# A change to a kernel

A Trainium2 kernel in raw Bass. Each change is traced through the code before it is run; then its result is given, and at the end why.

## The inputs

From the reference program:

~~~python
kernel_name = 'mk_adj_preln_d2_adj_r2_2c888b'
_drawn_inputs = setup_inputs
def setup_inputs(seed: int=0):
    np.random.seed(seed)
    _w = jnp.asarray
    def _rec_inputs():
        import jax
        import jax.numpy as jnp
        _gk = jax.random.key(seed)
        x = -0.001003 + 1 * jax.random.normal(jax.random.fold_in(_gk, 1), (6144, 128), jnp.float32)
        _a = jax.random.bernoulli(jax.random.fold_in(_gk, 2), 0.000325521, (6144, 6144))
        adj = _a.astype(jnp.int32)
        return (x, adj)
    x, adj = _rec_inputs()
    def _L0_gnn_setup():
        import jax, jax.numpy as jnp
        import numpy as np
        M = 6144
        N = 6144
        D = 128
        TEMPERATURE = 0.07
        NEG_PAD = jnp.float32(-2 ** 32 + 1)
        key = jax.random.key(seed)
        k1, k2, k3, k4 = jax.random.split(key, 4)
        xx_anchor = jax.random.normal(k1, (M, D), dtype=jnp.float32)
        inp = jax.random.normal(k2, (N, D), dtype=jnp.float32)
        adj = (jax.random.uniform(k3, (M, N)) < 0.002).astype(jnp.int32)
        limit = jnp.sqrt(6.0 / (D + D)).astype(jnp.float32)
        weight = jax.random.uniform(k4, (D, D), minval=-limit, maxval=limit, dtype=jnp.float32)
        return {'xx_anchor': xx_anchor, 'input': inp, 'adj': adj, 'weight': weight}
    _L0_gnn_all = _L0_gnn_setup()
    _L0_gnn_in = {k: v for k, v in _L0_gnn_all.items() if k in ('input', 'weight')}
    del _L0_gnn_all
    def _L1_gnn_setup():
        import jax, jax.numpy as jnp
        import numpy as np
        N = 4096
        IN = 128
        OUT = 128
        THR = 0.0001
        ALPHA = 0.2
        NEG = -1000000000.0
        key = jax.random.key(seed)
        k1, k2, k3, k4 = jax.random.split(key, 4)
        inp = jax.random.normal(k1, (N, IN), jnp.float32)
        W = jax.random.normal(k2, (IN, OUT), jnp.float32) * (1.414 * np.sqrt(2.0 / (IN + OUT)))
        a = jax.random.normal(k3, (2 * OUT, 1), jnp.float32) * (1.414 * np.sqrt(2.0 / (2 * OUT + 1)))
        adj = jax.random.randint(k4, (N, N), 0, 2, jnp.int32)
        return {'input': inp, 'W': W, 'a': a, 'adj': adj, 'M': N}
    _L1_gnn_all = _L1_gnn_setup()
    _L1_gnn_in = {k: v for k, v in _L1_gnn_all.items() if k in ('W', 'a')}
    del _L1_gnn_all
    return {'x': x, 'adj': adj, 'L0_gnn_input': _L0_gnn_in['input'], 'L0_gnn_weight': _L0_gnn_in['weight'], 'L1_gnn_W': _L1_gnn_in['W'], 'L1_gnn_a': _L1_gnn_in['a']}
def setup_inputs(seed=0):
    import zlib
    import numpy as np
    out = dict(_drawn_inputs(seed))
    spreads = {}
    factors = {}
    for name, (base, spread) in spreads.items():
        noise = np.random.default_rng([zlib.crc32(name.encode()), seed]).standard_normal(out[name].shape)
        drawn = base * np.exp(spread * noise) if base else spread * noise
        out[name] = jnp.asarray(drawn.astype(out[name].dtype))
    for name, factor in factors.items():
        out[name] = (out[name] * factor).astype(out[name].dtype)
    return out
~~~

## The kernel

This version passes the check below. Parts that the changes do not touch are left out, as marked.

~~~python
import concourse.bass as bass
from concourse import mybir
import itertools
from contextlib import ExitStack
F32 = mybir.dt.float32
BF16 = mybir.dt.bfloat16
I32 = mybir.dt.int32
U32 = mybir.dt.uint32
U8 = mybir.dt.uint8
F8 = mybir.dt.float8e4
ALU = mybir.AluOpType
ACT = mybir.ActivationFunctionType
AX = mybir.AxisListType.X
P = 128
EPS = 1e-5
TEMPERATURE = 0.07
NEG_PAD = float(-2 ** 32 + 1)
NEG = -1000000000.0
THR = 0.0001
ALPHA = 0.2
RSQRT_SEED = float(0x5F3759DF)
LIMIT = 0
class Chain:
    def __init__(self, eng, sem):
        self.eng, self.sem, self.n = eng, sem, 0
    def __call__(self, ins):
        self.n += 1
        ins.then_inc(self.sem, 1)
        self.eng.wait_ge(self.sem, self.n)
    def step(self):
        self.n += 1
        self.eng.sem_inc(self.sem, 1)
        self.eng.wait_ge(self.sem, self.n)
    def reset(self):
        self.eng.sem_clear(self.sem)
        self.n = 0
def rsqrt(nc, link, y, var, tmp, half):
    link(nc.vector.tensor_scalar(half, var, 0.5, None, ALU.mult))
    link(nc.vector.tensor_scalar(y.bitcast(I32), var.bitcast(I32), -0.5, RSQRT_SEED, ALU.mult, ALU.add))
    for _ in range(4):
        link(nc.vector.tensor_tensor(tmp, y, y, ALU.mult))
        link(nc.vector.tensor_tensor(tmp, tmp, half, ALU.mult))
        link(nc.vector.tensor_scalar(tmp, tmp, -1.0, 1.5, ALU.mult, ALU.add))
        link(nc.vector.tensor_tensor(y, y, tmp, ALU.mult))
def dense_path(nc, x, adj, inp, w0, w1, a, out, out_stored, stored):
    N, D = x.shape
    T = N // P
    C = 512
    NC = N // C
    Q = C // P
    x_v = x.rearrange("(t p) d -> p t d", p=P)
    inp_v = inp.rearrange("(t p) d -> p t d", p=P)
    out_v = out.rearrange("(t p) d -> p t d", p=P)
    a_v = a.rearrange("(k d) o -> d (k o)", k=2)
    with ExitStack() as ctx:
        def sb(name, shape, dt=F32):
            return ctx.enter_context(nc.sbuf_tensor("d_" + name, shape, dt))
        def sem(name):
            return ctx.enter_context(nc.semaphore("d_" + name))
        x_all = sb("x_all", [P, T, D])
        key_in = sb("key_in", [P, D])
        values = sb("values", [P, T, D])
        keys_t = sb("keys_t", [P, N])
        col_valid = sb("col_valid", [P, N], U8)
        adj_sb = sb("adj", [P, N], I32)
        mask = sb("mask", [P, N], U8)
        scores = sb("scores", [P, N])
        w_sb = sb("w", [P, 2, D])
        a_sb = sb("a", [P, 2])
        a_dst_b = sb("a_dst_b", [P, P])
        ones = sb("ones", [P, P])
        ident = sb("ident", [P, P])
        zero_c = sb("zero_c", [P, 1])
        stats = sb("stats", [P, 6])
        mv = sb("mv", [P, 2])
        rstd = sb("rstd", [P, 1])
        nt1 = sb("nt1", [P, 1])
        nt2 = sb("nt2", [P, 1])
        shift = sb("shift", [P, 1])
        hid = sb("hid", [P, D])
        hid_t = sb("hid_t", [P, P])
        proj_t = sb("proj_t", [P, P])
        src_all = sb("src_all", [P, T])
        dst_c = sb("dst_c", [P, P])
        leak = sb("leak", [P, 2, C])
        row_max = sb("row_max", [P, 1])
        row_sum = sb("row_sum", [P, 1])
        recip = sb("recip", [P, 1])
        top = sb("top", [P, 1])
        n_valid = sb("n_valid", [P, 1])
        factor = sb("factor", [P, 1])
        z = sb("z", [P, D])
        zneg = sb("zneg", [P, D])
        p_t = sb("p_t", [P, 2, C])
        def pb(name):
            return ctx.enter_context(nc.psum_tensor("d_" + name, [P, C], F32))
        sc_ps = [pb("sc0"), pb("sc1")]
        tp_ps = [pb("tp0"), pb("tp1")]
        out_ps = pb("out_ps")
        sm_ps = pb("sm_ps")
        loaded, chain = sem("loaded"), sem("chain")
        ident_z, ident_r, ones_r = sem("ident_z"), sem("ident_r"), sem("ones_r")
        bcast_r = sem("bcast_r")
        with nc.Block() as block:
            @block.sync
            def _(sp):
                sp.wait_ge(out_stored, stored)
                sp.dma_start(x_all[:], x_v).then_inc(loaded, 16)
                sp.dma_start(values[:], inp_v).then_inc(loaded, 16)
                sp.dma_start(w_sb[:, 0, :], w0).then_inc(loaded, 16)
                sp.dma_start(w_sb[:, 1, :], w1).then_inc(loaded, 16)
                sp.dma_start(a_sb[:], a_v, allow_slow_non_contiguous=True).then_inc(loaded, 16)
                sp.wait_ge(loaded, 80)
            @block.gpsimd
            def _(pool):
                pool.memset(ident[:], 0.0).then_inc(ident_z, 1)
                pool.memset(ones[:], 1.0).then_inc(ones_r, 1)
                pool.memset(zero_c[:], 0.0)
                pool.wait_ge(ident_z, 1)
                pool.affine_select(out=ident[:], in_=ident[:], compare_op=ALU.not_equal, fill=1.0, base=0,
                                   pattern=[[-1, P]], channel_multiplier=1).then_inc(ident_r, 1)
            @block.vector
            def _(dve):
                dve.wait_ge(loaded, 80)
                dve.wait_ge(ones_r, 1)
                nc.vector.tensor_scalar(a_dst_b[:], ones[:], a_sb[:, 1:2], None, ALU.mult).then_inc(bcast_r, 1)
            @block.scalar
            def _(act):
                act.wait_ge(ident_r, 1)
            @block.tensor
            def _(pe):
                pe.wait_ge(ident_r, 1)
        def layer_norm_relu(link, xt):
            link(nc.vector.bn_stats(stats[:], xt))
            link(nc.vector.bn_aggr(mv[:], stats[:]))
            link(nc.vector.tensor_scalar(mv[:, 1:2], mv[:, 1:2], EPS, None, ALU.add))
            rsqrt(nc, link, rstd[:], mv[:, 1:2], nt1[:], nt2[:])
            link(nc.vector.tensor_scalar(hid[:], xt, mv[:, 0:1], rstd[:], ALU.subtract, ALU.mult))
            return nc.vector.tensor_scalar(hid[:], hid[:], 0.0, None, ALU.max)
        with nc.Block() as block:
            key_loaded, key_turned, key_kept = sem("key_loaded"), sem("key_turned"), sem("key_kept")
            @block.sync
            def _(sp):
                sp.sem_inc(key_turned, 1)
                with sp.Fori(0, T) as t:
                    sp.wait_ge(key_turned, t + 1)
                    sp.dma_start(key_in[:], inp_v[:, t, :]).then_inc(key_loaded, 16)
            @block.tensor
            def _(pe):
                pe.wait_ge(ident_r, 1)
                pe.sem_inc(key_kept, 1)
                with pe.Fori(0, T) as t:
                    pe.wait_ge(key_loaded, t * 16 + 16)
                    pe.wait_ge(key_kept, t + 1)
                    nc.tensor.transpose(tp_ps[0][:, 0:P], key_in[:], ident[:]).then_inc(key_turned, 1)
            @block.scalar
            def _(act):
                with act.Fori(0, T) as t:
                    act.wait_ge(key_turned, t + 2)
                    nc.scalar.copy(keys_t[:, bass.ds(t * P, P)], tp_ps[0][:, 0:P]).then_inc(key_kept, 1)
        def attention(layer):
            def lsem(name):
                return sem(f"{name}{layer}")
            adj_loaded, adj_used = lsem("adj_loaded"), lsem("adj_used")
            hid_r, hid_turned, hid_kept = lsem("hid_r"), lsem("hid_turned"), lsem("hid_kept")
            proj_r, proj_kept = lsem("proj_r"), lsem("proj_kept")
            score_r, score_used = lsem("score_r"), lsem("score_used")
            filled, centred, exp_r, weights_r = lsem("filled"), lsem("centred"), lsem("exp_r"), lsem("weights_r")
            turned, turned_kept, mixed = lsem("turned"), lsem("turned_kept"), lsem("mixed")
            pool_step = lsem("pool_step")
            z_r, e_r, row_done = lsem("z_r"), lsem("e_r"), lsem("row_done")
            with nc.Block() as block:
                @block.sync
                def _(sp):
                    sp.sem_inc(adj_used, 1)
                    with sp.Fori(0, T) as t:
                        sp.wait_ge(adj_used, t + 1)
                        sp.dma_start(adj_sb[:], adj[bass.ds(t * P, P), :]).then_inc(adj_loaded, 16)
                @block.gpsimd
                def _(pool):
                    pool.sem_inc(mixed, 1)
                    with pool.Fori(0, T) as t:
                        pool.wait_ge(mixed, t + 1)
                        pool.sem_inc(pool_step, 1)
                        pool.wait_ge(pool_step, 1)
                        pool.memset(scores[:], NEG if layer else NEG_PAD).then_inc(filled, 1)
                        pool.sem_clear(pool_step)
                @block.vector
                def _(dve):
                    link = Chain(dve, chain)
                    with dve.Fori(0, T) as t:
                        xt = x_all[:, t, :]
                        if layer == 0:
                            layer_norm_relu(link, xt).then_inc(hid_r, 1)
                        dve.wait_ge(adj_loaded, t * 16 + 16)
                        if layer == 0:
                            link(nc.vector.tensor_scalar(mask[:], adj_sb[:], 0.0, None, ALU.is_gt))
                        else:
                            link(nc.vector.scalar_tensor_tensor(mask[:], adj_sb[:], 0.0, col_valid[:],
                                                                ALU.is_gt, ALU.mult, accum_out=n_valid[:]))
                        dve.sem_inc(adj_used, 1)
                        dve.wait_ge(filled, t + 1)
                        for c in range(NC):
                            cs = slice(c * C, (c + 1) * C)
                            if layer == 0:
                                dve.wait_ge(score_r, t * NC + (c + 1))
                                link.step()
                                s_new = sc_ps[c % 2][:]
                            else:
                                s_new = leak[:, c % 2, :]
                                link(nc.vector.tensor_scalar(s_new, keys_t[:, cs], src_now[:], None, ALU.add)
                                     if c else nc.vector.tensor_copy(src_now[:], src_all[:, bass.ds(t, 1)]))
                                if c == 0:
                                    link(nc.vector.tensor_scalar(s_new, keys_t[:, cs], src_now[:], None, ALU.add))
                                link(nc.vector.scalar_tensor_tensor(s_new, s_new, ALPHA, s_new, ALU.mult, ALU.max))
                            last = nc.vector.copy_predicated(scores[:, cs], mask[:, cs], s_new)
                            if layer == 0:
                                last.then_inc(score_used, 1)
                        if layer == 0:
                            dve.wait_ge(score_used, t * NC + NC)
                        else:
                            link(last)
                        link(nc.vector.reduce_max(row_max[:], scores[:], AX))
                        nc.vector.tensor_scalar(scores[:], scores[:], row_max[:], None,
                                                ALU.subtract).then_inc(centred, 1)
                        dve.wait_ge(exp_r, t + 1)
                        last = nc.vector.reciprocal(recip[:], row_sum[:])
                        link(last)
                        if layer:
                            link(nc.vector.tensor_scalar(scores[:], scores[:], recip[:], None, ALU.mult))
                            link(nc.vector.tensor_tensor(scores[:], scores[:], mask[:], ALU.mult))
                            link(nc.vector.reduce_max(top[:], scores[:], AX))
                            link(nc.vector.scalar_tensor_tensor(factor[:], top[:], THR, n_valid[:], ALU.is_gt, ALU.mult))
                            link(nc.vector.scalar_tensor_tensor(scores[:], scores[:], THR, scores[:],
                                                                ALU.is_ge, ALU.mult))
                            dve.sem_inc(weights_r, 1)
                        dve.wait_ge(mixed, t + 2)
                        if layer == 0:
                            link(nc.vector.scalar_tensor_tensor(xt, out_ps[:, 0:D], recip[:], xt, ALU.mult, ALU.add))
                        else:
                            link(nc.vector.scalar_tensor_tensor(z[:], out_ps[:, 0:D], factor[:], values[:, t, :],
                                                                ALU.mult, ALU.add))
                            nc.vector.tensor_scalar(zneg[:], z[:], 0.0, None, ALU.min).then_inc(z_r, 1)
                            link(nc.vector.tensor_scalar(z[:], z[:], 0.0, -1.0, ALU.max, ALU.add))
                            dve.wait_ge(e_r, t + 1)
                            link(nc.vector.tensor_tensor(z[:], z[:], zneg[:], ALU.add))
                            link(nc.vector.tensor_tensor(xt, xt, z[:], ALU.add))
                        dve.sem_inc(row_done, 1)
                        link.reset()
                @block.scalar
                def _(act):
                    with act.Fori(0, T) as t:
                        if layer == 0:
                            act.wait_ge(hid_turned, t + 1)
                            nc.scalar.copy(hid_t[:], sm_ps[:, 0:P]).then_inc(hid_kept, 1)
                            act.wait_ge(proj_r, t + 1)
                            nc.scalar.copy(proj_t[:], sm_ps[:, P:2 * P]).then_inc(proj_kept, 1)
                        act.wait_ge(centred, t + 1)
                        nc.scalar.activation(scores[:], scores[:], ACT.Exp, bias=zero_c[:],
                                             scale=1.0 if layer else 1.0 / TEMPERATURE,
                                             accum_out=row_sum[:]).then_inc(exp_r, 1)
                        for c in range(NC):
                            act.wait_ge(turned, t * NC + (c + 1))
                            nc.scalar.copy(p_t[:, c % 2, :], tp_ps[c % 2][:]).then_inc(turned_kept, 1)
                        if layer:
                            act.wait_ge(z_r, t + 1)
                            nc.scalar.activation(zneg[:], zneg[:], ACT.Exp, bias=zero_c[:], scale=1.0).then_inc(e_r, 1)
                @block.tensor
                def _(pe):
                    def mix(c):
                        for q in range(Q):
                            k = c * Q + q
                            last = nc.tensor.matmul(out_ps[:, 0:D], p_t[:, c % 2, q * P:(q + 1) * P], values[:, k, :],
                                                    start=(k == 0), stop=(k == T - 1))
                        return last
                    pe.sem_inc(row_done, 1)
                    with pe.Fori(0, T) as t:
                        if layer == 0:
                            pe.wait_ge(hid_r, t + 1)
                            nc.tensor.transpose(sm_ps[:, 0:P], hid[:], ident[:]).then_inc(hid_turned, 1)
                            pe.wait_ge(hid_kept, t + 1)
                            nc.tensor.matmul(sm_ps[:, P:2 * P], w_sb[:, 0, :], hid_t[:],
                                             start=True, stop=True).then_inc(proj_r, 1)
                            pe.wait_ge(proj_kept, t + 1)
                            for c in range(NC):
                                if c >= 2:
                                    pe.wait_ge(score_used, t * NC + (c - 1))
                                nc.tensor.matmul(sc_ps[c % 2][:], proj_t[:], keys_t[:, c * C:(c + 1) * C],
                                                 start=True, stop=True).then_inc(score_r, 1)
                            pe.wait_ge(exp_r, t + 1)
                        else:
                            pe.wait_ge(weights_r, t + 1)
                        pe.wait_ge(row_done, t + 1)
                        for c in range(NC):
                            if c >= 2:
                                pe.wait_ge(turned_kept, t * NC + (c - 1))
                            for q in range(Q):
                                k = c * Q + q
                                last = nc.tensor.transpose(tp_ps[c % 2][:, q * P:(q + 1) * P],
                                                           scores[:, k * P:(k + 1) * P], ident[:])
                            last.then_inc(turned, 1)
                            if c:
                                pe.wait_ge(turned_kept, t * NC + c)
                                mix(c - 1).then_inc(mixed_part, 1)
                        pe.wait_ge(turned_kept, t * NC + NC)
                        mix(NC - 1).then_inc(mixed, 1)
        mixed_part = sem("mixed_part")
        src_now = sb("src_now", [P, 1])
        attention(0)
        hid_r, hid_turned, hid_kept = sem("hid_r"), sem("hid_turned"), sem("hid_kept")
        both_r, both_kept, parts_r, parts_kept = sem("both_r"), sem("both_kept"), sem("parts_r"), sem("parts_kept")
        valid_kept = sem("valid_kept")
        with nc.Block() as block:
            @block.vector
            def _(dve):
                link = Chain(dve, chain)
                with dve.Fori(0, T) as t:
                    layer_norm_relu(link, x_all[:, t, :]).then_inc(hid_r, 1)
                    dve.wait_ge(parts_r, t + 1)
                    link(nc.vector.tensor_scalar(col_valid[:, bass.ds(t * P, P)], out_ps[:, 0:P], 0.0, None,
                                                 ALU.not_equal))
                    dve.sem_inc(valid_kept, 1)
                    link.reset()
            @block.tensor
            def _(pe):
                pe.wait_ge(bcast_r, 1)
                pe.sem_inc(valid_kept, 1)
                with pe.Fori(0, T) as t:
                    pe.wait_ge(hid_r, t + 1)
                    nc.tensor.transpose(tp_ps[0][:, 0:P], hid[:], ident[:]).then_inc(hid_turned, 1)
                    pe.wait_ge(hid_kept, t + 1)
                    nc.tensor.matmul(tp_ps[1][:, 0:P], hid_t[:], w_sb[:, 1, :], start=True, stop=True)
                    nc.tensor.matmul(tp_ps[1][:, P:2 * P], w_sb[:, 1, :], hid_t[:], start=True,
                                     stop=True).then_inc(both_r, 1)
                    pe.wait_ge(both_kept, 2 * t + 2)
                    pe.wait_ge(valid_kept, t + 1)
                    nc.tensor.matmul(sm_ps[:, 0:P], a_dst_b[:], proj_t[:], start=True, stop=True)
                    nc.tensor.matmul(out_ps[:, 0:P], ones[:], proj_t[:], start=True, stop=True)
                    nc.tensor.matmul(sm_ps[:, 2 * P:2 * P + 1], proj_t[:], a_sb[:, 0:1], start=True,
                                     stop=True).then_inc(parts_r, 1)
            @block.scalar
            def _(act):
                with act.Fori(0, T) as t:
                    act.wait_ge(hid_turned, t + 1)
                    nc.scalar.copy(hid_t[:], tp_ps[0][:, 0:P]).then_inc(hid_kept, 1)
                    act.wait_ge(both_r, t + 1)
                    nc.scalar.copy(values[:, t, :], tp_ps[1][:, 0:P]).then_inc(both_kept, 1)
                    nc.scalar.copy(proj_t[:], tp_ps[1][:, P:2 * P]).then_inc(both_kept, 1)
                    act.wait_ge(parts_r, t + 1)
                    nc.scalar.copy(keys_t[:, bass.ds(t * P, P)], sm_ps[:, 0:P]).then_inc(parts_kept, 1)
                    nc.scalar.copy(src_all[:, bass.ds(t, 1)], sm_ps[:, 2 * P:2 * P + 1]).then_inc(parts_kept, 1)
                    act.wait_ge(parts_kept, 2 * t + 2)
        attention(1)
        stored = sem("stored")
        with nc.Block() as block:
            @block.sync
            def _(sp):
                sp.dma_start(out_v, x_all[:]).then_inc(stored, 16)
                sp.wait_ge(stored, 16)
def fast_path(nc, x, adj, inp, w0, w1, a, out, overflow, out_stored):
    N, D = x.shape
    T = N // P
    B = 4
    SIZES = [B] * (T // B)
    PART = 16
    INP_AT = [8, 12, 16]
    NB = len(SIZES)
    FROM = [sum(SIZES[:b]) for b in range(NB)]
    FOLD = 512
    BLOCKS = N // FOLD
    G = 3
    THIRD = N // G
    TB = THIRD // FOLD
    RING = 5
    SIGNS = 4
    QUARTERS = 4
    NKEY = QUARTERS * 8
    LEVELS = 3
    SLOTS = 16
    BG = B * G
    LW = 2 * SLOTS + 1
    LP = LW + 1
    REC = D + 3
    BIAS_E = 127
    FAR = 1e30
    KEY_BITS = 9
    SMALL = 448
    PIECES = 3
    RW = PIECES * SLOTS
    GAP = 512.0
    Q = 8
    NQ = T // Q
    QG = Q * G
    PK = 3 * PIECES + 1
    BY_ACT = 9
    inp_v = inp.rearrange("(p t) d -> p t d", p=P)
    a_v = a.rearrange("(k d) o -> d (k o)", k=2)
    tables = [nc.dram_tensor(f"table{g}", [THIRD, REC], F32, kind="Internal").ap() for g in range(G)]
    def rows_of(tensor, b, start=0):
        t0, size = FROM[b] - start, SIZES[b]
        return tensor[t0 * P:(t0 + size) * P, :].rearrange("(p j) d -> p j d", j=size)
    def table_of(b):
        g = FROM[b] * P // THIRD
        return rows_of(tables[g], b, g * THIRD // P)
    def last_of(g):
        return max(b for b in range(NB) if FROM[b] * P < (g + 1) * THIRD)
    ctx = ExitStack()
    with ctx:
        def sb(name, shape, dt=F32):
            return ctx.enter_context(nc.sbuf_tensor(name, shape, dt))
        def sem(name):
            return ctx.enter_context(nc.semaphore(name))
        def bank(name):
            return ctx.enter_context(nc.psum_tensor(name, [P, 512], F32))
# ... lines 415 to 423 left out
        def E(g, first, count):
            if g == 0:
                return E0[:, first:first + count, :]
            at = first * REC if g == 2 else at_E1 + (first - Q) * REC if first >= Q else at_early + first * REC
            return arena[:, at:at + count * REC].rearrange("p (t c) -> p t c", c=REC)
# ... lines 429 to 459 left out
        X = sb("X", [P, 2, BG, D])
# ... lines 461 to 518 left out
        K = [bank("K0"), bank("K1")]
        SA, SB = bank("SA"), bank("SB")
        G0, G1 = bank("G0"), bank("G1")
        W0, W1 = bank("W0"), bank("W1")
        def spread_bank(t):
            return [G0, G1, W0, G0][t]
        def one_hot_bank(k):
            return [G1, G0][k % 2]
# ... lines 527 to 553 left out
        def tiles(b):
            return bass.ds(FROM[b], SIZES[b])
        def edges(b):
            return bass.ds(FROM[b] * G, SIZES[b] * G)
        def wait(eng, s, value):
            if value > 0:
                eng.wait_ge(s, value)
        def x_of(b):
            return X_late if b == NB - 1 else X[:, b % 2]
        def att_of(b):
            return {NB - 2: K[1], NB - 1: K[0]}.get(b, W1)
        p_e = SB[:, 288:288 + BG]
        def shares_of(i):
            return S3[i % 2][:, 256:256 + QG]
        def h_bank(b):
            return W0 if b == NB - 1 else W1
        def small_of(b):
            return SA[:, SMALL:SMALL + 3 * SIZES[b]]
        def cols(bank_, b):
            return bank_[:, 0:SIZES[b] * D].rearrange("p (b m) -> p b m", m=D)
        def quads(bank_):
            return bank_[:].rearrange("p (b m) -> p b m", b=B)
        X_flat = X[:].rearrange("p q e d -> p (q e d)")
        def late(start):
            return X_flat[:, start:start + B * D].rearrange("p (b d) -> p b d", d=D)
# ... lines 579 to 581 left out
        SEL = QG * RW
# ... lines 583 to 598 left out
        RPARTS = [sum((SIZES[k] * G + 3) // 4 for k in range(b)) for b in range(NB + 1)]
        def parts_of(b):
            return RPARTS[b + 1] - RPARTS[b]
# ... lines 602 to 606 left out
        def halves(j):
            return [b for b in range(NB) if FROM[b] // B == j]
        def rows4(j):
            return bass.ds(j * B, B)
        def rows8(i):
            return bass.ds(i * Q, Q)
        def edges8(i):
            return bass.ds(i * QG, QG)
        with nc.Block() as block:
            @block.sync
            def _(sp):
                def store(b):
                    sp.wait_ge(rec_r, b + 1)
                    sp.dma_start(table_of(b), hs[:, b % 2, 0:SIZES[b], :]).then_inc(table_stored[b % 2], 16)
                for n in range(NB):
                    for u in range(SIZES[n]):
                        for third in range(G):
                            load = (FROM[n] + u) * G + third
                            wait(sp, signed, load - RING + 1)
                            sp.dma_start(ring[:, load % RING, :],
                                         rows_of(adj, n)[:, u, third * THIRD:(third + 1) * THIRD]
                                         ).then_inc(adj_loaded[load % RING], 16)
                            if load == RING - 1:
                                sp.dma_start(w_sb[:, 0, :], w0).then_inc(w_loaded, 16)
                                sp.dma_start(w_sb[:, 1, :], w1).then_inc(w_loaded, 16)
                                sp.dma_start(a_sb[:, 0:2], a_v, allow_slow_non_contiguous=True).then_inc(w_loaded, 16)
                            if load == 1:
                                full = (NB - 2) * B
                                sp.dma_start(x_all[:, 0:full, :].rearrange("p (b j) d -> p b j d", j=B),
                                             x[0:full * P, :].rearrange("(b p j) d -> p b j d", p=P, j=B)
                                             ).then_inc(x_loaded, 16)
                                for b in (NB - 2, NB - 1):
                                    sp.dma_start(x_all[:, tiles(b), :], rows_of(x, b)).then_inc(x_loaded, 16)
                            if n >= 4 and u * G + third == 9 and n - 4 != last_of(1):
                                store(n - 4)
                            if load in INP_AT:
                                part = bass.ds(INP_AT.index(load) * PART, PART)
                                sp.dma_start(inp_sb[:, part, :], inp_v[:, part, :]).then_inc(inp_loaded, 16)
                for b in range(NB - 4, NB):
                    store(b)
                for q in range(2):
                    sp.wait_ge(table_stored[q], 16 * len(range(q, NB, 2)))
                def own(j):
                    for b in halves(j):
                        at = FROM[b] - j * B
                        sp.dma_start(hs[:, j % 2, at:at + SIZES[b], :], table_of(b)).then_inc(h2_r[j % 2], 16)
                own(0)
                own(1)
                for j in range(T // B + 1):
                    if j + 2 < T // B:
                        sp.wait_ge(own_r, j + 1)
                        own(j + 2)
                    if j >= 1:
                        sp.wait_ge(out_r, j)
                        for b in halves(j - 1):
                            sp.dma_start(rows_of(out, b), x_all[:, tiles(b), :]).then_inc(out_stored, 16)
            @block.gpsimd
            def _(pool):
# ... lines 665 to 719 left out
                def records(g, first, last):
                    for t in range(first, last):
                        pool.indirect_dma_start(
                            out=E(g, t, 1)[:, 0, :], out_offset=None, in_=tables[g],
                            in_offset=bass.IndirectOffsetOnAxis(ap=idx_near[:, t, g:g + 1], axis=0)
                        ).then_inc(E_r[g][t // Q], 16)
                def third_stored(g):
                    for q in range(2):
                        pool.wait_ge(table_stored[q], 16 * len(range(q, last_of(g) + 1, 2)))
# ... lines 729 to 767 left out
                def convert(n, c):
                    load = FROM[n] * G + c
                    act.wait_ge(adj_loaded[load % RING], (load // RING + 1) * 16)
                    wait(act, folded, load - SIGNS + 1)
                    nc.scalar.activation(sign[:, load % SIGNS, :], ring[:, load % RING, :], ACT.Sign, bias=half_c[:],
                                         scale=1.0, saturate=False).then_inc(signed, 1)
# ... lines 774 to 781 left out
                def keep_turned_x(b):
                    act.wait_ge(hx_turned, b + 1)
                    wait(act, g_made, b)
                    nc.scalar.copy(hx_t[:, 0:SIZES[b]], cols(W0, b)).then_inc(hx_kept, 1)
                def keep_high(b):
                    act.wait_ge(g_made, b + 1)
                    wait(act, spread_r, FROM[b])
                    nc.scalar.copy(g3[:, 0, 0:SIZES[b]], cols(W0, b)).then_inc(g_high, 1)
                def keep_R(b):
                    for i in range(0, SIZES[b] * G, 4):
                        width = min(4, SIZES[b] * G - i)
                        act.wait_ge(R_made, RPARTS[b] + i // 4 + 1)
                        nc.scalar.copy(R_all[:, bass.ds(FROM[b] * G + i, width), :],
                                       one_hot_bank(i // 4)[:, 0:width * P].rearrange("p (e r) -> p e r", r=P),
                                       saturate=False).then_inc(R_r, 1)
                def keep_RT(b):
                    for i in range(0, SIZES[b] * G, 4):
                        width = min(4, SIZES[b] * G - i)
                        act.wait_ge(RT_made, RPARTS[b] + i // 4 + 1)
                        nc.scalar.copy(RT_all[:, bass.ds(FROM[b] * G + i, width), :],
                                       one_hot_bank(parts_of(b) + i // 4)[:, 0:width * P].rearrange("p (e r) -> p e r", r=P),
                                       saturate=False).then_inc(RT_r, 1)
                def keep_h(b):
                    act.wait_ge(h_r, b + 1)
                    wait(act, table_stored[b % 2], 16 * (b // 2))
                    nc.scalar.copy(hs[:, b % 2, 0:SIZES[b], 0:D], cols(h_bank(b), b)).then_inc(h_kept, 1)
                def store(b):
                    act.wait_ge(rec_r, b + 1)
                    act.dma_start(table_of(b), hs[:, b % 2, 0:SIZES[b], :]).then_inc(table_stored[b % 2], 16)
                def exponent(b):
                    act.wait_ge(centred, b + 1)
                    nc.scalar.activation(ex[:, 0:SIZES[b]], sc[:, 0:SIZES[b]], ACT.Exp, bias=zero_c[:],
                                         scale=1.0 / TEMPERATURE).then_inc(ex_r, 1)
                def exponent_of_edges(b):
                    act.wait_ge(d_r, b + 1)
                    nc.scalar.activation(x_e[:, 0:SIZES[b] * G], d_e[:, 0:SIZES[b] * G], ACT.Exp, bias=zero_c[:],
                                         scale=1.0 / TEMPERATURE).then_inc(exp_e_r, 1)
                def hidden(b):
                    act.wait_ge(ln_r, b + 1)
                    wait(act, hid_turned, b)
                    for t in range(SIZES[b]):
                        last = nc.scalar.activation(hid[:, t, :], x_all[:, FROM[b] + t, :], ACT.Relu,
                                                    bias=shift[:, t:t + 1], scale=rstd[:, t:t + 1])
                    last.then_inc(hid_r, 1)
                def keep_turned(b):
                    act.wait_ge(hid_turned, b + 1)
                    wait(act, h_r, b)
                    nc.scalar.copy(hid_t[:, 0:SIZES[b]], cols(h_bank(b), b)).then_inc(hid_kept, 1)
# ... lines 830 to 832 left out
                    def more(count):
                        for c in itertools.islice(loads, count):
                            convert(n, c)
# ... lines 836 to 885 left out
                def elu_parts(j):
                    wait(act, out_r, j - 1)
                    act.wait_ge(att2_r, j + 1)
                    nc.scalar.activation(zr[j % 2], quads(att2[j % 4]), ACT.Relu, bias=zero_c[:], scale=-1.0).then_inc(neg_r, 1)
                    act.wait_ge(neg_r, j + 1)
                    nc.scalar.activation(zr[j % 2], zr[j % 2], ACT.Exp, bias=zero_c[:], scale=-1.0).then_inc(e_r, 1)
                def scale_last_edges(i):
                    act.wait_ge(w_act_r, i + 1)
                    wait(act, att2_r, 2 * i)
                    for e in range(BG - BY_ACT, BG):
                        last = nc.scalar.activation(RTp2[1][:, e, :], RT_all[:, (2 * i + 1) * BG + e, :], ACT.Copy,
                                                    scale=w_act[:, e - BG + BY_ACT:e - BG + BY_ACT + 1])
                    last.then_inc(scaled_r, 1)
                def exponent2(i):
                    act.wait_ge(cen2, i + 1)
                    nc.scalar.activation(ex2, sc2, ACT.Exp, bias=zero_c[:], scale=1.0).then_inc(ex2_r, 1)
                def exponent2_of_edges(i):
                    act.wait_ge(d2_r, i + 1)
                    nc.scalar.activation(x2_e, u_e.rearrange("p t g -> p (t g)"), ACT.Exp, bias=zero_c[:],
                                         scale=1.0).then_inc(exp2_e_r, 1)
# ... lines 906 to 926 left out
                def find(b, u):
                    tile = FROM[b] + u
                    dve.wait_ge(folded, G * (tile + 1))
                    w = FOLD // QUARTERS
                    for q in range(QUARTERS):
                        last = nc.vector.max(keys[:, b % 2, u, q, :], K[tile % 2][:, q * w:(q + 1) * w])
                    last.then_inc(keys_used, 1)
# ... lines 934 to 1039 left out
                def split_g(b):
                    size = SIZES[b]
                    dve.wait_ge(g_high, b + 1)
                    link(tt(g_r[:, 0:size], cols(W0, b), g3[:, 0, 0:size], ALU.subtract))
                    link(copy(g3[:, 1, 0:size], g_r[:, 0:size]))
                    tt(g3[:, 2, 0:size], g_r[:, 0:size], g3[:, 1, 0:size], ALU.subtract).then_inc(g3_r, 1)
# ... lines 1046 to 1063 left out
                def differences(b):
                    n_e = SIZES[b] * G
                    dve.wait_ge(pe_r, b + 1)
                    link(nc.vector.reduce_sum(
                        mie[:, 0:n_e], SB[:, B * RW:B * RW + n_e * 2 * PIECES].rearrange("p (e c k) -> p e k c", c=PIECES, k=2),
                        AX))
                    tt(d_e[:, 0:n_e], s_e[:, b % 2, 0:n_e], mie[:, 0:n_e, 0], ALU.subtract).then_inc(d_r, 1)
# ... lines 1071 to 1077 left out
                def rsqrt_of(rstd_, var_, half_, newton_):
                    link(ts(rstd_.bitcast(I32), var_.bitcast(I32), -0.5, RSQRT_SEED, ALU.mult, ALU.add))
                    for _ in range(3):
                        link(tt(newton_, rstd_, rstd_, ALU.mult))
                        link(tt(newton_, newton_, half_, ALU.mult))
                        link(stt(rstd_, newton_, 1.5, rstd_, ALU.add, ALU.mult))
# ... lines 1084 to 1095 left out
                def rows_without_edges(b):
                    wait(dve, att_r, b)
                    for t in range(SIZES[b]):
                        last = ts(no_row[:, t, :], ident[:], empty_all[:, FROM[b] + t:FROM[b] + t + 1], None, ALU.mult)
                    last.then_inc(no_row_r, 1)
                def add_attention(b):
                    add_rows(b)
                    statistics(b)
                    means(b)
                def add_rows(b):
                    dve.wait_ge(hx_r, b + 1)
                    dve.wait_ge(att_r, b + 1)
                    link(tt(x_all[:, tiles(b), :], x_all[:, tiles(b), :], cols(att_of(b), b), ALU.add))
                def statistics(b):
                    for t in range(SIZES[b]):
                        last = nc.vector.bn_stats(stats[:, t, :], x_all[:, FROM[b] + t, :])
                    link(last)
                def means(b):
                    for t in range(SIZES[b]):
                        last = nc.vector.bn_aggr(mv[:, t, :], stats[:, t, :])
                    link(last)
                def norms(b):
                    ts(var[:], mv[:, :, 1], EPS, None, ALU.add)
                    link(ts(half_var[:], mv[:, :, 1], EPS, -0.5, ALU.add, ALU.mult))
                    wait(dve, hid_r, b)
                    rsqrt_of(rstd[:], var[:], half_var[:], newton[:])
                    stt(shift[:], mv[:, :, 0], -1.0, rstd[:], ALU.mult, ALU.mult).then_inc(ln_r, 1)
# ... lines 1123 to 1210 left out
                def pieces_of_own():
                    link(copy(pk_parts[:, :, 0, 0], src_all[:]))
                    link(tt(src_w[:], src_all[:], pk_parts[:, :, 0, 0], ALU.subtract))
                    link(copy(pk_parts[:, :, 1, 0], src_w[:]))
                    tt(pk_parts[:, :, 2, 0], src_w[:], pk_parts[:, :, 1, 0], ALU.subtract).then_inc(src_r, 1)
                def take_third(i, g):
                    dve.wait_ge(E_r[g][i], Q * 16)
                    pieces = E(g, i * Q, Q)[:, :, D:D + 2].bitcast(BF16)[:, :, 0:PIECES]
                    return tt(sel[i][:, :, g], ohs_all[:, edges8(i), :].rearrange("p (t g) s -> p t g s", g=G)[:, :, g, :]
                              .unsqueeze(2).broadcast_to([P, Q, PIECES, SLOTS]),
                              pieces.unsqueeze(3).broadcast_to([P, Q, PIECES, SLOTS]), ALU.mult)
                def take_early(i):
                    if i >= len(sel_at):
                        dve.wait_ge(rows2_r, i - len(sel_at) + 1)
                    for g in range(G - 1):
                        last = take_third(i, g)
                    last.then_inc(take_early_r, 1)
                def take(i):
                    take_third(i, G - 1).then_inc(take_r, 1)
# ... lines 1230 to 1248 left out
                def spread_shares(i):
                    return S3[i % 2][:, 0:QG * PK].rearrange("p (e k) -> p e k", k=PK)
# ... lines 1251 to 1270 left out
                def shares2(j):
                    wait(dve, att2_r, j - 1)
                    w = shares_of(j // 2)[:, (j % 2) * BG:(j % 2 + 1) * BG]
                    n_e = BG if j % 2 == 0 else BG - BY_ACT
                    tt(RTp2[j % 2][:, 0:n_e], RT_all[:, bass.ds(j * BG, n_e), :],
                       w[:, 0:n_e].unsqueeze(2).broadcast_to([P, n_e, P]), ALU.mult).then_inc(RTp2_r, 1)
                def result(j):
                    dve.wait_ge(neg_r, j + 1)
                    link(stt(x_all[:, rows4(j), :], quads(att2[j % 4]), 0.0, x_all[:, rows4(j), :], ALU.max, ALU.add))
                    dve.wait_ge(e_r, j + 1)
                    stt(x_all[:, rows4(j), :], zr[j % 2], -1.0, x_all[:, rows4(j), :], ALU.add, ALU.add).then_inc(out_r, 1)
# ... lines 1282 to 1358 left out
                            pe.wait_ge(RT_r, RPARTS[b] + k - 1)
                        for e in range(4 * k, 4 * k + width):
                            last = mm(one_hot_bank(n + k)[:, (e - 4 * k) * P:(e - 4 * k + 1) * P], below[:, e, :], step_of[:],
                                      start=True, stop=True)
                        last.then_inc(RT_made, 1)
                def edges_lists(b):
                    pe.wait_ge(R_r, RPARTS[b + 1])
                    pe.wait_ge(lists3_r, b + 1)
                    for t in range(SIZES[b]):
                        for g in range(G):
                            e = t * G + g
                            last = mm(SA[:, e * LW:(e + 1) * LW], R_all[:, FROM[b] * G + e, :],
                                      lists3[:, b % 2, t, g, 0:LW], start=True, stop=True)
                    last.then_inc(lists_r, 1)
                def rows(b):
                    pe.wait_ge(so_r, b + 1)
                    pe.wait_ge(RT_r, RPARTS[b + 1])
                    for t in range(SIZES[b]):
                        for g in range(G):
                            e = t * G + g
                            last = mm(SB[:, t * RW:(t + 1) * RW], RT_all[:, FROM[b] * G + e, :],
                                      pick3[:, e].rearrange("p c s -> p (c s)"), start=(g == 0), stop=(g == G - 1))
                    last.then_inc(rows_r, 1)
                def edge_shares(b):
                    pe.wait_ge(p_r, b + 1)
                    for t in range(SIZES[b]):
                        for g in range(G):
                            e = t * G + g
                            at = B * RW + e * 2 * PIECES
                            last = mm(SB[:, at:at + 2 * PIECES], R_all[:, FROM[b] * G + e, :],
                                      mi3[:, t].rearrange("p c k -> p (c k)"), start=True, stop=True)
                    last.then_inc(pe_r, 1)
                def attend(b):
                    pe.wait_ge(no_row_r, b + 1)
                    pe.wait_ge(RTp_r, b + 1)
                    if att_of(b) is W1:
                        wait(pe, h_kept, b)
                    for t in range(SIZES[b]):
                        for g in range(G):
                            e = t * G + g
                            mm(att_of(b)[:, t * D:(t + 1) * D], RTp[:, e, :], x_of(b)[:, e, :],
                               start=(g == 0), stop=False)
                        last = mm(att_of(b)[:, t * D:(t + 1) * D], no_row[:, t, :], mean_b[:], start=False, stop=True)
                    last.then_inc(att_r, 1)
                def turn_hx(b):
                    pe.wait_ge(hx_r, b + 1)
                    wait(pe, g3_r, b)
                    wait(pe, spread_used, FROM[b])
                    for t in range(SIZES[b]):
                        last = tr(W0[:, t * P:(t + 1) * P], hx[:, t, :], ident[:])
                    last.then_inc(hx_turned, 1)
                def project_hx(b):
                    pe.wait_ge(hx_kept, b + 1)
                    for t in range(SIZES[b]):
                        last = mm(W0[:, t * D:(t + 1) * D], hx_t[:, t, :], w_sb[:, 0, :], start=True, stop=True)
                    last.then_inc(g_made, 1)
                def turn_hid(b):
                    pe.wait_ge(hid_r, b + 1)
                    if h_bank(b) is W1:
                        wait(pe, h_kept, b)
                    else:
                        pe.wait_ge(spread_used, T)
                    for t in range(SIZES[b]):
                        last = tr(h_bank(b)[:, t * P:(t + 1) * P], hid[:, t, :], ident[:])
                    last.then_inc(hid_turned, 1)
                def project_hid(b):
                    pe.wait_ge(hid_kept, b + 1)
                    pe.wait_ge(lists_kept, min(b + 3, NB))
                    wait(pe, rec_r, b)
                    for t in range(SIZES[b]):
                        mm(h_bank(b)[:, t * D:(t + 1) * D], hid_t[:, t, :], w_sb[:, 1, :], start=True, stop=True)
                        last = mm(small_of(b)[:, 3 * t:3 * t + 3], hid_t[:, t, :], w1_s[:], start=True, stop=True)
                    last.then_inc(h_r, 1)
                for n in range(NB + 5):
                    b1, b2, b3, b4 = n - 1, n - 2, n - 3, n - 4
                    loads = iter(range(SIZES[n] * G if n < NB else 0))
                    def more(count):
                        for c in itertools.islice(loads, count):
                            fold(n, c)
                    if n == NB + 2:
                        edge_shares(b3)
                        attend(b3)
                        turn_hid(b4)
                        project_hid(b4)
                        continue
                    if 0 <= b3 < NB:
                        edge_shares(b3)
                    more(1)
                    if 0 <= b2 < NB:
                        project_hx(b2)
                    if 0 <= b4 < NB:
                        turn_hid(b4)
                    more(1)
                    if 0 <= b4 < NB:
                        project_hid(b4)
                    more(2)
                    if 0 <= b3 < NB:
                        if b3 == 0:
                            pe.wait_ge(mean_kept, 1)
                        attend(b3)
                    if 0 <= b1 < NB:
                        first_edges(b1)
                    more(1)
                    if 0 <= b2 < NB:
                        spread(b2, 0)
                    more(1)
                    if 0 <= b2 < NB:
                        spread(b2, 1)
                        spread(b2, 2)
                        spread(b2, 3)
                    more(1)
                    if 0 <= b1 < NB:
                        make_R(b1)
                        turn_hx(b1)
                        edges_lists(b1)
                    if 0 <= b2 < NB:
                        rows(b2)
                    if 0 <= b1 < NB:
                        make_RT(b1)
                    more(5)
                    if n == 0:
                        pe.wait_ge(pool_const, 1)
                        pe.wait_ge(w_loaded, 48)
                        tr(W0[:, 0:P], w_sb[:, 1, :], ident[:]).then_inc(wt_r, 1)
                        pe.wait_ge(wt_kept, 1)
                        mm(W0[:, P:P + 3], w1_t[:], a_sb[:], start=True, stop=True).then_inc(ws_r, 1)
                        pe.wait_ge(ws_kept, 1)
                    if n == 1:
                        pe.wait_ge(inp_summed, 1)
                        mm(W1[:, 0:D], ones[:], inp_sum[:], start=True, stop=True).then_inc(mean_r, 1)
                pe.wait_ge(over_r, 1)
                mm(SB[0:1, 511:512], over1[:], ones[:, 0:1], start=True, stop=True).then_inc(over_sum, 1)
                def rows2(i):
                    pe.wait_ge(take_r, i + 1)
                    for t in range(Q):
                        last = score_of_third(i, t, G - 1)
                    last.then_inc(rows2_r, 1)
                def score_of_third(i, t, g):
                    return mm(S2[i % 2][:, t * RW:(t + 1) * RW], RT_all[:, (i * Q + t) * G + g, :],
                              sel[i][:, t, g].rearrange("p c s -> p (c s)"), start=False,
                              stop=(t == Q - 1 and g == G - 1))
                def rows2_early(i):
                    pe.wait_ge(src_r, 1)
                    wait(pe, cen2, i - 1)
                    parts = S2[i % 2][:, 0:Q * RW].rearrange("p (t c s) -> p t c s", t=Q, c=PIECES)
                    mm(parts, ident_b[:], pk_parts[:, rows8(i), :, 0].unsqueeze(3).broadcast_to([P, Q, PIECES, SLOTS]),
                       start=True, stop=False)
                    mm(parts[:, :, 0, :], ident_b[:], pen_all[:, rows8(i), :], start=False, stop=False)
                    pe.wait_ge(take_early_r, i + 1)
                    for t in range(Q):
                        for g in range(G - 1):
                            score_of_third(i, t, g)
                def edge_shares2(i):
                    pe.wait_ge(pk_r, i + 1)
                    for t in range(Q):
                        for g in range(G):
                            e = t * G + g
                            last = mm(S3[i % 2][:, e * PK:(e + 1) * PK], R_all[:, i * QG + e, :], pk3[:, i * Q + t, :],
                                      start=True, stop=True)
                    last.then_inc(shares2_r, 1)
                def own_rows2(j):
                    wait(pe, out_r, j - 3)
                    pe.wait_ge(h2_r[j % 2], 16 * sum(len(halves(k)) for k in range(j % 2, j + 1, 2)))
                    mm(quads(att2[j % 4]), ident[:], h2[j % 2], start=True, stop=False).then_inc(own_r, 1)
                def attend2(j):
                    pe.wait_ge(RTp2_r, j + 1)
                    if j % 2 == 1:
                        pe.wait_ge(scaled_r, j // 2 + 1)
                    for t in range(B):
                        for g in range(G):
                            last = mm(att2[j % 4][:, t * D:(t + 1) * D], RTp2[j % 2][:, t * G + g, :],
                                      E(g, j * B + t, 1)[:, 0, 0:D], start=False, stop=(t == B - 1 and g == G - 1))
                    last.then_inc(att2_r, 1)
                for i in range(NQ + 2):
                    if i == 0:
                        rows2_early(i)
                    if 0 <= i - 1 < NQ:
                        own_rows2(2 * (i - 1))
                    if i < NQ:
                        rows2(i)
                    if i == NQ:
                        own_rows2(2 * (i - 1) + 1)
                    if 0 <= i - 1 < NQ:
                        attend2(2 * (i - 1))
                    if i < NQ:
                        edge_shares2(i)
                    if 0 <= i - 1 < NQ - 1:
                        own_rows2(2 * (i - 1) + 1)
                    if 0 <= i - 1 < NQ:
                        attend2(2 * (i - 1) + 1)
                    if i + 1 < NQ:
                        rows2_early(i + 1)
    return 16 * NB
def build(nc, *args):
    with nc.sbuf_tensor("overflow", [P, 1], I32) as overflow, nc.semaphore("out_stored") as out_stored:
        stored = fast_path(nc, *args, overflow, out_stored)
        overflowed = nc.values_load(overflow[0:1, 0:1], min_val=0, max_val=4 * P)
        with nc.If(overflowed > LIMIT):
            dense_path(nc, *args, out_stored, stored)
        nc.end_ifs()
        nc.sync.wait_ge(out_stored, stored)
INPUTS = ["x", "adj", "L0_gnn_input", "L0_gnn_weight", "L1_gnn_W", "L1_gnn_a"]
def kernel(**inputs):
    import numpy as np
    import concourse.bacc as bacc
    from concourse.bass_utils import run_bass_kernel_spmd
    nc = bacc.Bacc("TRN2", target_bir_lowering=False, num_devices=1)
    arrays, args = {}, []
    for name in INPUTS:
        array = np.ascontiguousarray(inputs[name])
        arrays["in_" + name] = array
        args.append(nc.dram_tensor("in_" + name, array.shape, mybir.dt.from_np(array.dtype), kind="ExternalInput").ap())
    out = nc.dram_tensor("out_x", arrays["in_x"].shape, F32, kind="ExternalOutput").ap()
    build(nc, *args, out)
    result = run_bass_kernel_spmd(nc, [arrays], core_ids=[0])
    return result.results[0]["out_x"]
~~~

## The check

Each version is built for the chip and then run in the instruction-level simulator with its race detector on. The run must end, and the outputs must be finite and agree with the reference within bounds. A version can fail by a data race, a semaphore race, a deadlock, NaN or inf, wrong values, a read of memory that it has not written, or a refusal by the build. The simulator fills memory that was never written with NaN and refuses most reads of bytes that still belong to an earlier tile. The race detector takes semaphore waits and drains, with what follows from them, as order. Queue order serves between TensorE's matmuls and transposes, except in the row-tile case below; on another engine it does not order a compute instruction's write after an earlier compute instruction's read, whatever the distance. It also counts as data races, when nothing orders them, two engines on one PSUM bank and 32-partition quadrant, reads included; two matmuls from different row tiles of one tiling mode into one bank and quadrant; and two Pool instructions in which different Q7 cores both read or both write the same 16 partitions, the cores being counted from each operand's start partition. A wait on an engine's compute instruction covers its earlier compute instructions. Most reads of SBUF or PSUM bytes last written under another tensor's name are refused, padding included.

## Change 1, to the kernel above

~~~diff
--- before.py
+++ after.py
@@ -1556,7 +1556,6 @@
         with nc.If(overflowed > LIMIT):
             dense_path(nc, *args, out_stored, stored)
         nc.end_ifs()
-        nc.sync.wait_ge(out_stored, stored)
 INPUTS = ["x", "adj", "L0_gnn_input", "L0_gnn_weight", "L1_gnn_W", "L1_gnn_a"]
 def kernel(**inputs):
     import numpy as np
~~~

### Trace

1. One hunk: it deletes `nc.sync.wait_ge(out_stored, stored)`, the last line of `build`, after `nc.end_ifs()`. It touches semaphore `out_stored`, the SP queue and, through the stores that increment it, DRAM `out` and SBUF `x_all`. No instruction, operand, shape, bank or allocation is added.

2. Increments of `out_stored`. The printed lines show one site, in the SP body of `fast_path`: `sp.dma_start(rows_of(out, b), x_all[:, tiles(b), :]).then_inc(out_stored, 16)`. N = 6144, T = 48, B = 4, NB = 12, FROM[b] = 4b, so `halves(j)` = [j]. The loop runs j = 0..12. Trip j = 0: no store. Trip j = 1: waits `out_r` >= 1, stores b = 0, rows 0..511, count 16. Trip j = 6: b = 5, rows 2560..3071, count 96. Trip j = 12: b = 11, rows 5632..6143, count 192. This agrees with `return 16 * NB` = 192.

3. Waits on `out_stored`. Two are printed: `sp.wait_ge(out_stored, stored)` at the head of `dense_path`, and the removed line. The `stored` of `build` is the integer 192; `stored = sem("stored")` in `dense_path` rebinds only the local name. With the branch untaken, no printed wait remains on the twelve stores.

4. Can the removal block anything? The deleted line increments nothing and is the last SP instruction in `build`, so no engine depends on it. A deadlock has no source here. No `sem_clear` of `out_stored` is printed, and both waits asked for the full 192, so no wait at a partial count is created that different increments could meet.

5. Branch taken. Do the dense loads or the dense store meet the fast stores? SP first waits for 192, then loads `d_x_all` and the rest. The Pool memsets of the dense block do not wait on `out_stored`, but the deleted line stood after `nc.end_ifs()` and never ordered them. The final `sp.dma_start(out_v, x_all[:])` follows the wait for 192 on SP and is closed by `sp.wait_ge(stored, 16)`. On this path the deleted wait was met already. Which path runs depends on `overflow`, whose writer is among the lines left out; both paths are therefore traced.

6. Branch untaken: is `x_all` written while a store reads it? Store b reads tiles 4b..4b+3 after `out_r` >= b + 1. `result(j)` makes its last write to `rows4(j)` in the instruction carrying `.then_inc(out_r, 1)`; its earlier write is linked before it. Later calls write other tiles: `result(11)` writes tiles 44..47 while store 10 reads tiles 40..43. After the block, `build` holds only `nc.values_load(overflow[0:1, 0:1], ...)`, a read of a different tensor allocated outside `fast_path`, and the branch. All of these stood before the deleted line, so it ordered none of them.

7. Is `out` touched twice? The stores cover rows 512b..512b+511, disjoint, 12 × 512 = 6144 rows, each named once by `(p j) d -> p j d`. No printed instruction reads `out` on the chip. A data race needs a second access, and the only other writer is the dense store, ordered in step 5.

8. The real suspicion: can the program end while stores are in flight, leaving rows of `out` unwritten? The Trainium skill, in "DMA: Bandwidth & Descriptors", states that only the full completion increment shows that data has landed, and that neither engine nor queue orders DMAs. So by the printed lines the last store, issued just after `result(11)`, has no completion wait, and on hardware the host's read is no longer guarded in this code. What the exit of `nc.Block()` or the end of the program waits for, the Trainium skill does not say. In the terms of the check, the failure would be NaN rows in `out` or a complaint about an unwaited increment. Each store is issued with its data ready and depends on no further semaphore, so each can complete; the race rules stated concern pairs of accesses and waits against increments, and steps 4 to 7 found no such pair.

9. Weighing. No fault is certain on any schedule: nothing hangs, no operand changes, no unordered pair of accesses appears. The riskiest access is the store of b = 11 from `x_all` tiles 44..47; its read is closed by `sp.wait_ge(out_r, j)` at j = 12, and its overlap with the dense store by `sp.wait_ge(out_stored, stored)` in `dense_path`. Its completion before the end of the run stays open: possible faults, in order, are an increment flagged at the end (C), then unwritten output rows (E). The forecast is a pass, with that reservation.

Verdict before the run: it passes the check (chance of passing: 76 in 100).

### Result

The version failed with a semaphore race.

~~~text
SemaphoreRace: The program ends on core 0 but no engine of the core is ordered after these semaphore increments. Wait for each on core 0 before the program ends (a plain Pool drain also waits for Pool's own DMAs):
  semaphore $100 out_stored: SP (I-407) (incremented it to 144), SP (I-409) (incremented it to 160), SP (I-411) (incremented it to 176), SP (I-413) (incremented it to 192)
~~~

## Why change 1 failed

Another version passed the same check. Against the failing version:

~~~diff
--- before.py
+++ after.py
@@ -113,6 +113,7 @@
                 sp.wait_ge(loaded, 80)
             @block.gpsimd
             def _(pool):
+                pool.wait_ge(out_stored, stored)
                 pool.memset(ident[:], 0.0).then_inc(ident_z, 1)
                 pool.memset(ones[:], 1.0).then_inc(ones_r, 1)
                 pool.memset(zero_c[:], 0.0)
@@ -1556,6 +1557,7 @@
         with nc.If(overflowed > LIMIT):
             dense_path(nc, *args, out_stored, stored)
         nc.end_ifs()
+        nc.sync.wait_ge(out_stored, stored)
 INPUTS = ["x", "adj", "L0_gnn_input", "L0_gnn_weight", "L1_gnn_W", "L1_gnn_a"]
 def kernel(**inputs):
     import numpy as np
~~~

The change removed `nc.sync.wait_ge(out_stored, stored)`, the only printed wait on the output stores when `nc.If(overflowed > LIMIT)` is not entered. The message implies that path ran: `dense_path` opens with `sp.wait_ge(out_stored, stored)`, which would have covered 192. The message states the deciding rule: every increment by a DMA needs an engine ordered after it before the program ends.

Trip j issues store b = j − 1, raising `out_stored` to 16j. The values 144, 160, 176 and 192 are trips 9 to 12, stores b = 8 to 11, rows 4096 to 6143 of `out`. Stores 0 to 7 are absent from the message; `own(11)` is issued in trip 9, after store 7 and before store 8, and `own_rows2(11)` waits for it on `h2_r`.

The passing version restores the wait after `nc.end_ifs()`. Its other new line, `pool.wait_ge(out_stored, stored)`, stands in `dense_path`, which the failing run did not enter, so the restored wait is the difference that counts. This cures the fault: the Trainium skill, "DMA: Bandwidth & Descriptors", states that the full increment means the data has landed, and 192 is the total of all twelve stores. On a chip the program could end with four stores in flight (not run).

The trace in hindsight. Step 8 reached the cause and let it go. It named "a complaint about an unwaited increment", then closed with "steps 4 to 7 found no such pair". It assumed that a store able to complete needs nobody ordered after it.

The evidence stood in step 3: "no printed wait remains on the twelve stores". The message counts as a semaphore race a DMA's increment that no engine is ordered after when the program ends, and nothing waits for store 11 on that path under any schedule. Step 4 tested for a deadlock, a `sem_clear` and waits at partial counts, never the increments left without a wait. Step 9's "No fault is certain on any schedule" is therefore false for the untaken branch.

Step 8 named only the last store as having no completion wait; four are uncovered, those issued after `own(11)`. The counts of step 2 (16, 96, 192) and the rows and tiles of steps 6 and 7 hold.

To carry over. When a change deletes a wait on a DMA's completion semaphore, follow each branch to the end of the program and name, for every increment, the wait that still comes after it. A final store with none (and, if it is one of Pool's own DMAs, no plain Pool drain after it either) is a semaphore race even though no other access touches its bytes.
